# A change to a kernel

A Trainium2 kernel in raw Bass. Each change is traced through the code before it is run; then its result is given, and at the end why.

## The inputs

The reference program's inputs, by name, type and shape:

~~~text
x: float32 [32, 128, 128]
ctx_1024: float32 [32, 128, 128]
L0_xattn_Wq: float32 [128, 128]
L0_xattn_Wk: float32 [128, 128]
L0_xattn_Wv: float32 [128, 128]
L0_xattn_Wo: float32 [128, 128]
L0_ffn_norm_weight: float32 [128]
L0_ffn_router_w: float32 [8, 128]
L0_ffn_sw1: float32 [128, 512]
L0_ffn_sb1: float32 [512]
L0_ffn_sw2: float32 [512, 128]
L0_ffn_sb2: float32 [128]
L0_ffn_ew1: float32 [8, 128, 512]
L0_ffn_eb1: float32 [8, 512]
L0_ffn_ew2: float32 [8, 512, 128]
L0_ffn_eb2: float32 [8, 128]
L1_xattn_w_q: float32 [128, 128]
L1_xattn_w_k: float32 [128, 128]
L1_xattn_w_v: float32 [128, 128]
L1_xattn_w_o: float32 [128, 128]
L1_ffn_Wg: float32 [8, 128]
L1_ffn_ln_scale: float32 [8, 128]
L1_ffn_ln_bias: float32 [8, 128]
L1_ffn_W1: float32 [8, 128, 32]
L1_ffn_b1: float32 [8, 32]
L1_ffn_W2: float32 [8, 32, 128]
L1_ffn_b2: float32 [8, 128]
~~~

## The kernel

This version passes the check below. Parts that the changes do not touch are left out, as marked.

~~~python
from contextlib import ExitStack
import numpy as np
import concourse.bass as bass
from concourse import mybir
P = 128
B = 32
H, D = 16, 8
BLK = 8
GB = 4
G = B // GB
GT = GB * P
E0, HID = 8, 512
# ... lines 13 to 15 left out
SLOTS = 3
# ... lines 17 to 19 left out
Q_TERMS = (0, 0, 0, 1, 1, 2)
K_TERMS = (0, 1, 2, 0, 1, 0)
STACK_ROWS = 16 * len(Q_TERMS)
# ... lines 23 to 33 left out
EPS_LN, EPS_RMS, EPS_TOP = 1e-5, 1e-8, 1e-6
# ... lines 35 to 41 left out
def wait(eng, sem, value):
    if not (isinstance(value, int) and value <= 0):
        eng.wait_ge(sem, value)
# ... lines 45 to 54 left out
class Kernel:
# ... lines 56 to 59 left out
    def sb(self, name, shape, dtype=F32):
        return self.ctx.enter_context(self.nc.sbuf_tensor(name, shape, dtype))
    def sem(self, name):
        self.open_sems.append(self.nc.alloc_semaphore(name=name))
        return self.open_sems[-1]
# ... lines 65 to 71 left out
        for sem, value in counts:
            wait(eng, sem, value)
    def sems(self, prefix, names):
        return {n: self.sem(f"{prefix}_{n}") for n in names.split()}
# ... lines 76 to 91 left out
            self.head_rows = self.sb("head_rows", [P, 2, BLK, P], BF16)
# ... lines 93 to 99 left out
            self.half = self.sb("half", [P, 8])
            self.zero = self.sb("zero", [P, 1])
# ... lines 102 to 109 left out
    def consts(self):
        nc = self.nc
        done = self.const_done = nc.alloc_semaphore(name="const_done")
        ii = self.sb("iota_int", [P, 8], mybir.dt.int32)
        with nc.Block() as block:
            @block.gpsimd
            def _(pool):
# ... lines 117 to 122 left out
                nc.gpsimd.tensor_copy(self.ident16[:], self.ident[:]).then_inc(done, 1)
                nc.gpsimd.tensor_copy(self.iota8[:], ii[:]).then_inc(done, 1)
                nc.gpsimd.memset(self.half[:], -0.5).then_inc(done, 1)
                nc.gpsimd.memset(self.zero[:], 0.0).then_inc(done, 1)
                nc.gpsimd.memset(self.zeros[:], 0.0).then_inc(done, 1)
                nc.gpsimd.memset(self.slots[:], 0).then_inc(done, 1)
    def make_head_rows(self, pool, done, part):
        nc = self.nc
        if part == 0:
            nc.gpsimd.memset(self.head_rows[:], 0.0).then_inc(done, 1)
        pool.wait_ge(done, 1 + part)
        nc.gpsimd.affine_select(out=self.head_rows[:], in_=self.head_rows[:], compare_op=ALU.not_equal, fill=1.0,
                                base=-STACK_ROWS - BLK * part, pattern=[[-2 * BLK, 2], [-1, BLK], [0, P]],
                                channel_multiplier=1).then_inc(done, 1)
    def transpose_in(self, pe, bank, src, **kw):
        for j in range(GB):
            last = self.nc.tensor.transpose(self.psum[:, bank, j * P:(j + 1) * P], src[:, j * P:(j + 1) * P],
                                            self.ident[:])
        return last
# ... lines 142 to 157 stand in the diff
            v_all = sb("v", [P, B, P])
            parts = [sb(f"{n}_parts", [P, 2, 3, GT], BF16) for n in "qk"]
            q_stack = sb("q_stack", [P, SLOTS, BLK * GT], BF16)
            k_stack = sb("k_stack", [P, 2, SLOTS, BLK * GT], BF16)
            bn = sb("bn", [P, GB, 6])
            mv = sb("mv", [P, GB, 2])
            veps = sb("veps", [P, GB])
            rstd = sb("rstd", [P, GB])
            negmax = sb("negmax", [P, 2, 2, BLK])
            nm_cols = sb("nm_cols", [P, 2, P], BF16)
            nm_parts = nm_cols[:, :, STACK_ROWS:P].rearrange("p r (a n b) -> p r a n b", a=2, n=2)
            v_st = sb("v_st", [P, 2, 2 * V_HALF])
            v_par = v_st[:].rearrange("p r (n x) -> p r n x", n=2)[:, :, :, 0:BLK * V_COLS]
            v_heads = v_par.rearrange("p r n (m c) -> p r n m c", c=V_COLS)
            u = sb("u", [P, 2, P])
            rden = sb("rden", [P, BLK, 2])
# ... lines 174 to 176 left out
            t2 = [sb(f"t2_{n}", [P, GT]) for n in "qk"] if rope else None
            rot = [sb(f"rot_{n}", [P, GT]) for n in "qk"] if rope else None
            rest = [sb(f"rest_{n}", [P, GT]) for n in "qk"]
            w_q, w_qs, w_k, w_ks, w_v, w_o = (self.attn_w[:, n] for n in range(6))
            weights = ((w_q, w_qs), (w_k, w_ks))
# ... lines 182 to 192 stand in the diff
            y_heads = y[:].rearrange("p (n m d) -> p m n d", n=2, m=BLK)
            qk = "qk"
            def four(ap):
                return ap.rearrange("p (b t) -> p b t", b=GB)
            def at(t, offset, first=0):
                g, j = (t - offset) // GB + 2, (t - offset) % GB
                return g if j == first and 0 <= g < G else None
            def ring(g):
                return g % SLOTS, g // SLOTS + 1
            with nc.Block() as block:
                @block.sync
                def _(sp):
                    def load_c(g):
                        wait(sp, s["c_tr"], g - 1)
                        sp.dma_start(four(self.c_in[:, g % 2]), self.ins["ctx"][:, bass.ts(g, GB)],
                                     ).then_inc(c_in[g % 2], 16)
                    if l == 0:
                        sp.dma_start(self.x[:, 0:GB], self.ins["x"][:, 0:GB]).then_inc(x_in[0], 16)
                    load_c(0)
                    sp.dma_start(self.attn_w[:], self.ins[f"attn_w{l}"]).then_inc(s["w_in"], 16)
                    if rope:
                        sp.dma_start(self.rope_t[:], self.ins["rope"]).then_inc(s["w_in"], 16)
                    load_c(1)
                    if l == 0:
                        for g in range(1, G):
                            sp.dma_start(self.x[:, bass.ts(g, GB)], self.ins["x"][:, bass.ts(g, GB)],
                                         ).then_inc(x_in[g], 16)
                    def stack(g, w, part):
# ... lines 221 to 227 stand in the diff
                                continue
                            src = parts[w][:, g % 2, part]
                            if w == 0:
                                sp.dma_start(q_stack[16 * t:16 * t + 16, slot], src).then_inc(stacked[slot], 16)
                            else:
                                for par in range(2):
                                    r0 = 16 * t + 8 * par
                                    sp.dma_start(k_stack[r0:r0 + 8, par, slot], src[64 * par:64 * par + 64],
                                                 ).then_inc(stacked[slot], 16)
# ... lines 237 to 243 left out
                def _(pool):
# ... lines 245 to 247 left out
                    nc.gpsimd.memset(nm_cols[:], 0.0).then_inc(s["nm_zero"], 1)
                    nc.gpsimd.memset(v_st[:], 0.0).then_inc(s["v_zero"], 1)
                    pool.wait_ge(s["v_zero"], 1)
                    pool.wait_ge(s["nm_zero"], 1)
                    for r in range(2):
                        nc.gpsimd.memset(v_heads[:, r, :, :, D:D + 1], 1.0).then_inc(s["v_st"], 1)
                    def gather(b):
                        wait(pool, s["routed"], b - YG + 1)
                        for n in range(2):
                            pool.indirect_dma_start(yg[:, b % YG, n], None, self.ys[:],
# ... lines 258 to 264 stand in the diff
                        nc.gpsimd.tensor_tensor(rstd[:], veps[:], self.half[:, 0:GB], ALU.pow).then_inc(s["rstd"], 1)
                    def rotate(w, g):
                        n = qk[w]
                        pool.wait_ge(s["t1_" + n], g + 1)
                        pool.wait_ge(s["t2_" + n], g + 1)
                        nc.gpsimd.tensor_tensor(rot[w][:], rot[w][:], t2[w][:], ALU.add).then_inc(s["rot_" + n], 1)
                    def remainder(w, g):
                        n = qk[w]
                        pool.wait_ge(s["high_" + n], g + 1)
                        wait(pool, s["low_" + n], g)
                        nc.gpsimd.tensor_tensor(rest[w][:], rot[w][:], parts[w][:, g % 2, 0], ALU.subtract,
                                                ).then_inc(s["rest_" + n], 1)
                    def low(w, g):
                        n = qk[w]
                        pool.wait_ge(s["mid_" + n], g + 1)
                        nc.gpsimd.tensor_tensor(parts[w][:, g % 2, 2], rest[w][:], parts[w][:, g % 2, 1], ALU.subtract,
                                                ).then_inc(s["low_" + n], 1)
                    def values(b):
                        pool.wait_ge(s["v_out"], b // GB + 1)
                        if b == 0:
                            pool.wait_ge(s["v_st"], 2)
                        wait(pool, s["pv"], 2 * (b - 1))
                        nc.gpsimd.tensor_copy(v_heads[:, b % 2, :, :, 0:D],
                                              v_all[:, b].rearrange("p (n m d) -> p n m d", n=2, d=D),
                                              ).then_inc(s["v_st"], 1)
                    def split(b):
                        r = b % 2
                        pool.wait_ge(s["negmax"], 4 * b + 4)
                        wait(pool, s["nm_tr"], b - 1)
                        nc.gpsimd.tensor_copy(nm_parts[:, r, :, 0], negmax[:, r]).then_inc(s["split_high"], 1)
# ... lines 295 to 345 stand in the diff
                        act.wait_ge(s["rest_" + n], g + 1)
                        nc.scalar.activation(parts[w][:, g % 2, 1], rest[w][:], ACT.Copy).then_inc(s["mid_" + n], 1)
                    def exp(unit, b):
                        n = 2 * b + unit
# ... lines 350 to 356 stand in the diff
                        wait(act, s["u_tr"], b)
                        nc.scalar.activation(u[:].rearrange("p a t -> p (a t)"), ps[:, PV_BANK, 0:2 * P], ACT.Copy,
                                             ).then_inc(s["u_out"], 1)
                    def copy_nm(b):
                        act.wait_ge(s["nm_tr"], b + 1)
                        wait(act, s["p2"], 2 * (b - SLOTS * GB) + 2)
                        rows = q_stack[STACK_ROWS:P, b // GB % SLOTS].rearrange(
                            "p (b j t) -> p b j t", b=BLK, j=GB)[:, :, b % GB]
                        nc.scalar.activation(rows, nm_psum[STACK_ROWS:P].unsqueeze(1).to_broadcast(
                            [MAX_ROWS, BLK, P]), ACT.Copy).then_inc(s["nm_out"], 1)
                    def copy_yT(b):
# ... lines 368 to 401 stand in the diff
                        if l == 0 and t >= 0 and t % GB == 1 and t < B:
                            rows = self.xs[:].rearrange("(c p) d -> p c d", p=P)
                            act.dma_start(rows[:, bass.ts(t // GB, n)], self.zeros[:].unsqueeze(1).to_broadcast([P, n, P]),
# ... lines 405 to 413 stand in the diff
                            rows = k_stack[STACK_ROWS:P, par, slot].rearrange("p (b j t) -> p b j t", b=BLK, j=GB)
                            nc.vector.tensor_copy(rows, self.head_rows[STACK_ROWS:P, par].unsqueeze(2).to_broadcast(
                                [P - STACK_ROWS, BLK, GB, P])).then_inc(s["zeroed"], 1)
                    def routed(b):
                        dve.wait_ge(gathered[b % YG], 32 * (b // YG + 1))
                        nc.vector.scalar_tensor_tensor(self.x[:, b], yg[:, b % YG, 0], self.gates[:, b, 0:1],
                                                       self.x[:, b], ALU.mult, ALU.add).then_inc(s["routed0"], 1)
                    def routed_second(b):
# ... lines 422 to 448 stand in the diff
                            last = nc.vector.tensor_scalar(self.xn[:, j * P:(j + 1) * P], self.x[:, GB * g + j],
                                                           mv[:, j, 0:1], rstd[:, j:j + 1], ALU.subtract, ALU.mult)
# ... lines 451 to 473 stand in the diff
                            wait(dve, s["split"], b - 1)
                        nc.vector.tensor_reduce(negmax[:, b % 2, :, 2 * unit:2 * unit + 2].rearrange("p n b -> p b n"),
                                                ps[:, P1_BANK + unit % 2].rearrange("p (b n t) -> p b n t", b=2, n=2),
                                                AX, ALU.max, negate=True).then_inc(s["negmax"], 1)
                    def add_x(b):
                        dve.wait_ge(s["o_mm"], b + 1)
                        nc.vector.tensor_tensor(self.x[:, b], ps[:, TAIL_BANK, 2 * P:3 * P], self.x[:, b], ALU.add,
                                                ).then_inc(s["x_add"], 1)
                    def normalise(b):
                        dve.wait_ge(s["u_tr"], b + 1)
                        nc.vector.reciprocal(rden[:], sums[:, :, :, D]).then_inc(s["den"], 1)
                        dve.wait_ge(s["den"], b + 1)
                        wait(dve, s["y_tr"], b)
# ... lines 487 to 563 stand in the diff
                        c0 = blk * GT + b % GB * P
                        return q_stack[0:rows, b // GB % SLOTS, c0:c0 + P]
                    def k_cols(b, blk, rows, par):
                        c0 = blk * GT + b % GB * P
                        return k_stack[0:rows, par, b // GB % SLOTS, c0:c0 + P]
                    def p1(b, unit):
                        wait(pe, s["negmax"], 4 * b + unit - 1)
                        for j in range(2):
                            blk = 2 * unit + j
                            last = nc.tensor.matmul(ps[:, P1_BANK + unit % 2, 2 * j * P:2 * (j + 1) * P],
                                                    q_cols(b, blk, STACK_ROWS), k_cols(b, blk, STACK_ROWS, slice(0, 2)),
                                                    start=True, stop=True)
# ... lines 576 to 586 stand in the diff
                        if half == 0:
                            pe.wait_ge(s["v_st"], b + 3)
                            wait(pe, s["u_out"], b)
                            if b + 1 < B:
                                pe.wait_ge(s["nm_out"], b + 2)
                        pe.wait_ge(s["exps"], 2 * b + half + 1)
# ... lines 593 to 598 left out
                        last.then_inc(s["pv"], 1)
                    def transpose_nm(b):
                        pe.wait_ge(s["split"], b + 1)
                        wait(pe, s["u_out"], b - 1)
                        nc.tensor.transpose(nm_psum, nm_cols[:, b % 2], self.ident16[:]).then_inc(s["nm_tr"], 1)
                    def output(b):
                        pe.wait_ge(s["yT"], b + 1)
                        nc.tensor.matmul(ps[:, TAIL_BANK, 2 * P:3 * P], yT[:], w_o, start=True, stop=True
                                         ).then_inc(s["o_mm"], 1)
                    def transpose_u(b):
                        pe.wait_ge(s["u_out"], b + 1)
                        wait(pe, s["x_add"], b)
                        for n in range(2):
                            last = nc.tensor.transpose(ps[:, TAIL_BANK, bass.ts(n, P)], u[:, n], self.ident[:])
                        last.then_inc(s["u_tr"], 1)
                    def transpose_y(b):
                        pe.wait_ge(s["y"], b + 1)
# ... lines 616 to 663 stand in the diff
                        if 0 <= t - 3 < B:
                            transpose_y(t - 3)
    def ffn0(self):
        nc, ps = self.nc, self.psum
        s = self.sems("f0", """small_in b2_rows sel tri iota b1_tr b2_tr b1_out b2_out b_hi b_rest b_mid b_low rows_zero
# ... lines 669 to 672 left out
        chunk_in = [self.sem(f"f0_chunk_in{r}") for r in range(CHUNKS_IN)]
        stored = [self.sem(f"f0_stored{r}") for r in range(CHUNKS_OUT)]
        experts_in = [self.sem(f"f0_experts_in{r}") for r in range(2)]
        UP_BANK, OUT_BANK, T_BANK, MISC_BANK, PFX_BANK = 0, 4, 5, 6, 7
        U_BANKS, H_BANKS, X_BANKS, A_BANKS = (0, 1), (2, 3), (5, 6), (4, 7)
# ... lines 678 to 680 left out
        xn = self.x_norm
        xT, outT = self.temp[:, 0:2], self.temp[:, 2]
        with ExitStack() as local:
            def sb(name, shape, dtype=F32):
                return local.enter_context(nc.sbuf_tensor(f"f0_{name}", shape, dtype))
# ... lines 686 to 698 left out
            bn = sb("bn", [P, 2, GB, 6])
            mv = sb("mv", [P, B, 2])
            veps = sb("veps", [P, B])
# ... lines 702 to 721 left out
            after = sb("after", [1, NSLOT, E0 - 1], BF16)
            blockf = sb("blockf", [1, NSLOT])
            block_of = sb("block_of", [1, NSLOT], U32)
            w_in = sb("w_in", [P, 2, 2, HID])
# ... lines 726 to 745 left out
            with nc.Block() as block:
# ... lines 747 to 827 left out
                def _(act):
# ... lines 829 to 846 left out
                    def high(g, hb):
                        act.wait_ge(s["relu"], HB * g + hb + 1)
                        wait(act, s["down"], HB * (g - 1) + hb + 1)
                        nc.scalar.activation(h_hi[:, hb], hid[:, hb], ACT.Copy).then_inc(s["h_hi"], 1)
# ... lines 851 to 904 left out
                def _(dve):
                    def statistics(g):
                        for j in range(GB):
                            last = nc.vector.bn_stats(bn[:, g % 2, j], self.x[:, GB * g + j])
                        last.then_inc(s["stats"], 1)
                        dve.wait_ge(s["stats"], g + 1)
                        for j in range(GB):
                            last = nc.vector.bn_aggr(mv[:, GB * g + j], bn[:, g % 2, j])
                        last.then_inc(s["mv"], 1)
                    def norm(g):
# ... lines 915 to 1020 left out
                        nc.vector.tensor_copy(self.slots[:], slotf[:]).then_inc(s["slot"], 1)
# ... lines 1022 to 1085 left out
                def _(pe):
# ... lines 1087 to 1163 left out
                    def block_up(k):
                        e = experts[k] = pe.value_load(block_of[0:1, k:k + 1], min_val=0, max_val=E0 - 1)
                        bank = ps[:, U_BANKS[k % 2]]
# ... lines 1167 to 1181 left out
                    def block_down(k):
                        e = experts.pop(k)
                        bank = ps[:, A_BANKS[k % 2]]
# ... lines 1185 to 1210 left out
    def ffn1(self):
        nc, ps = self.nc, self.psum
# ... lines 1213 to 1219 left out
        with ExitStack() as local:
            def sb(name, shape, dtype=F32):
                return local.enter_context(nc.sbuf_tensor(f"f1_{name}", shape, dtype))
# ... lines 1223 to 1233 left out
            bn = sb("bn", [P, 2, GB, 6])
            mv = sb("mv", [P, 2, GB, 2])
            veps = sb("veps", [P, 2, GB])
            rstd = sb("rstd", [P, 2, GB])
# ... lines 1238 to 1248 left out
            with nc.Block() as block:
# ... lines 1250 to 1306 left out
                def _(dve):
                    def statistics(g, which, src, stats, mvs, ready):
# ... lines 1309 to 1315 left out
                    def norm(g, which, src, dst, mvs, ready, read, done):
# ... lines 1317 to 1498 left out
~~~

## The check

Each version is built for the chip and then run in the instruction-level simulator with its race detector on. The run must end, and the outputs must be finite and agree with the reference within bounds. A version can fail by a data race, a semaphore race, a deadlock, NaN or inf, wrong values, a read of memory that it has not written, or a refusal by the build. The simulator fills memory that was never written with NaN and refuses most reads of bytes that still belong to an earlier tile.

## Change 1, to the kernel above

~~~diff
--- before.py
+++ after.py
@@ -142,16 +142,21 @@
     def attention(self, l):
         nc, ps = self.nc, self.psum
         rope = l == 0
-        s = self.sems(f"a{l}", """w_in stats mv veps rstd xn xn_tr c_tr xT cT mm_q mms_q mm_k mms_k v_mm
+        s = self.sems(f"a{l}", """w_in stats mv veps rstd xn xn_tr c_tr xT cT mm_q mm_k v_mm
             t1_q t2_q rot_q t1_k t2_k rot_k high_q high_k rest_q rest_k mid_q mid_k low_q low_k v_out
-            slot_ready zeroed head_rows p1 negmax nm_zero split_high split nm_tr nm_out
+            zeroed head_rows p1 negmax nm_zero split_high split nm_tr nm_out
             p2 exps v_zero v_st pv u_out u_tr den y y_tr yT o_mm x_add routed0 routed""")
         x_in = [self.sem(f"a{l}_x_in{g}") for g in range(G)]
         c_in = [self.sem(f"a{l}_c_in{r}") for r in range(2)]
         stacked = [self.sem(f"a{l}_stacked{r}") for r in range(SLOTS)]
         gathered = [self.sem(f"a{l}_gathered{r}") for r in range(YG)]
-        X_AT, V_AT, K_AT, Q_AT = (0, 3, 1, 2) if rope else (2, 1, 1, 3)
-        FIRST = -14
+        cleared = [self.sem(f"a{l}_cleared{r}") for r in range(SLOTS)]
+        C_AT, V_AT, K_AT, Q_AT, X_AT = (-4, -1, -2, 0, -2) if rope else (-4, -1, -3, 2, 1)
+        STAT_AT, NORM_AT = (-9, -4) if rope else (-6, -1)
+        HIGH_AT = (2, 2) if rope else (0, 0)
+        MID_AT = (3, 3) if rope else (1, 3)
+        GATHER = 16
+        FIRST = -17
         with ExitStack() as local:
             def sb(name, shape, dtype=F32):
                 return local.enter_context(nc.sbuf_tensor(f"a{l}_{name}", shape, dtype))
@@ -182,11 +187,7 @@
             cos4 = self.rope_t[:, 0:1].to_broadcast([P, GB, P])
             sin4 = self.rope_t[:, 1:2].to_broadcast([P, GB, P])
             pt = self.temp[:].rearrange("p (r a) n -> p r (a n)", r=2).rearrange("p r (a b t) -> p r a b t", a=2, b=4)
-            P1_BANK, P2_BANK, PV_BANK, TAIL_BANK = 0, 2, 6, 7
-            A_BANK, B_BANK = 0, 1
-            K_BANK, KS_BANK = (A_BANK, B_BANK) if rope else (B_BANK, None)
-            Q_BANK, QS_BANK = (A_BANK, B_BANK) if rope else (B_BANK, None)
-            X_BANK = B_BANK if rope else A_BANK
+            P1_BANK, P2_BANK, A_BANK, B_BANK, PV_BANK, TAIL_BANK = 0, 2, 4, 5, 6, 7
             nm_psum = ps[:, PV_BANK].bitcast(BF16)[:, 4 * P:5 * P]
             sums = ps[:, TAIL_BANK, 0:2 * P].rearrange("p (m c) -> p m c", c=32)[:, :, 0:V_COLS].rearrange(
                 "p m (n d) -> p m n d", n=2)
@@ -221,7 +222,7 @@
                         slot = g % SLOTS
                         sp.wait_ge(s[("high_", "mid_", "low_")[part] + qk[w]], g + 1)
                         if part == 0 and w == 1:
-                            sp.wait_ge(s["slot_ready"], min(g, SLOTS - 1) + 1)
+                            sp.wait_ge(cleared[slot], 1)
                             wait(sp, s["p2"], 2 * GB * (g - SLOTS + 1))
                         for t in range(len(Q_TERMS)):
                             if (Q_TERMS, K_TERMS)[w][t] != part:
@@ -258,7 +259,7 @@
                                                     bass.IndirectOffsetOnAxis(self.slots[:, b, n:n + 1], 0),
                                                     ).then_inc(gathered[b % YG], 16)
                     def inverse_std(g):
-                        pool.wait_ge(s["mv"], 2 * g + 2)
+                        pool.wait_ge(s["mv"], GB * (g + 1))
                         nc.gpsimd.tensor_scalar(veps[:], mv[:, :, 1], EPS_LN, None, ALU.add).then_inc(s["veps"], 1)
                         pool.wait_ge(s["veps"], g + 1)
                         wait(pool, s["xn"], 2 * g)
@@ -295,51 +296,47 @@
                         pool.wait_ge(s["split_high"], b + 1)
                         nc.gpsimd.tensor_tensor(nm_parts[:, r, :, 1], negmax[:, r], nm_parts[:, r, :, 0],
                                                 ALU.subtract).then_inc(s["split"], 1)
-                    for t in range(FIRST, B + 1):
+                    for t in range(FIRST, B + 2):
                         if 0 <= t - 1 < B:
-                            values(t - 1)
-                        g = at(t, X_AT - 3)
+                            split(t - 1)
+                        if 0 <= t - 2 < B:
+                            values(t - 2)
+                        for w, offset in ((1, K_AT), (0, Q_AT)):
+                            g = at(t, offset + 1)
+                            if rope and g is not None:
+                                rotate(w, g)
+                            g = at(t, offset + HIGH_AT[w])
+                            if rope and g is not None:
+                                remainder(w, g)
+                            g = at(t, offset + MID_AT[w])
+                            if g is not None:
+                                low(w, g)
+                        g = at(t, STAT_AT + 3)
                         if g is not None:
                             inverse_std(g)
-                        if rope:
-                            for w, offset in ((0, Q_AT), (1, K_AT)):
-                                g = at(t, offset)
-                                if g is not None:
-                                    rotate(w, g)
-                        if rope:
-                            for w, offset in ((1, K_AT + 1), (0, Q_AT + 1)):
-                                g = at(t, offset)
-                                if g is not None:
-                                    remainder(w, g)
-                        for w, offset in ((0, Q_AT + (2 if rope else 1)), (1, K_AT + (2 if rope else 1))):
-                            g = at(t, offset)
-                            if g is not None:
-                                low(w, g)
-                        if l == 1 and 0 <= t + 14 < B:
-                            gather(t + 14)
-                        if 0 <= t < B:
-                            split(t)
+                        if l == 1 and 0 <= t + GATHER < B:
+                            gather(t + GATHER)
                 @block.scalar
                 def _(act):
                     def copy_c(g):
                         act.wait_ge(s["c_tr"], g + 1)
                         wait(act, s["v_mm"], g - 1)
-                        wait(act, s["mms_k" if rope else "mm_k"], g - 1)
-                        nc.scalar.activation(self.cT[:, g % 2], ps[:, A_BANK], ACT.Copy).then_inc(s["cT"], 1)
+                        wait(act, s["mm_k"], (2 if rope else 1) * (g - 1))
+                        nc.scalar.activation(self.cT[:, g % 2], ps[:, B_BANK], ACT.Copy).then_inc(s["cT"], 1)
                     def copy_x(g):
                         act.wait_ge(s["xn_tr"], g + 1)
-                        wait(act, s["mms_q" if rope else "mm_q"], g - 1)
-                        nc.scalar.activation(self.xT[:, g % 2], ps[:, X_BANK], ACT.Copy).then_inc(s["xT"], 1)
+                        wait(act, s["mm_q"], (2 if rope else 1) * (g - 1))
+                        nc.scalar.activation(self.xT[:, g % 2], ps[:, B_BANK], ACT.Copy).then_inc(s["xT"], 1)
                     def copy_v(g):
                         act.wait_ge(s["v_mm"], g + 1)
-                        nc.scalar.activation(v_all[:, bass.ts(g, GB)], four(ps[:, A_BANK]), ACT.Copy).then_inc(s["v_out"], 1)
+                        nc.scalar.activation(v_all[:, bass.ts(g, GB)], four(ps[:, B_BANK]), ACT.Copy).then_inc(s["v_out"], 1)
                     def high(w, g):
                         n = qk[w]
                         act.wait_ge(s[("rot_" if rope else "mm_") + n], g + 1)
                         if g >= 2:
                             slot, turns = ring(g - 2)
                             act.wait_ge(stacked[slot], 16 * STACKS * turns)
-                        nc.scalar.activation(parts[w][:, g % 2, 0], rot[w][:] if rope else ps[:, (Q_BANK, K_BANK)[w]],
+                        nc.scalar.activation(parts[w][:, g % 2, 0], rot[w][:] if rope else ps[:, A_BANK],
                                              ACT.Copy).then_inc(s["high_" + n], 1)
                     def middle(w, g):
                         n = qk[w]
@@ -350,7 +347,7 @@
                         act.wait_ge(s["p2"], n + 1)
                         wait(act, s["pv"], n - 1)
                         nc.scalar.activation(pt[:, unit].rearrange("p a b t -> p (a b t)"),
-                                             ps[:, P2_BANK + 2 * unit:P2_BANK + 2 * unit + 2].rearrange("p a n -> p (a n)"),
+                                             ps[:, P2_BANK:P2_BANK + 2].rearrange("p a n -> p (a n)"),
                                              ACT.Exp, scale=SCALE).then_inc(s["exps"], 1)
                     def copy_u(b):
                         act.wait_ge(s["pv"], 2 * b + 2)
@@ -368,34 +365,30 @@
                         act.wait_ge(s["y_tr"], b + 1)
                         wait(act, s["o_mm"], b)
                         nc.scalar.activation(yT[:], ps[:, TAIL_BANK, 0:P], ACT.Copy).then_inc(s["yT"], 1)
+                    for slot in range(1, SLOTS):
+                        words = k_stack[0:STACK_ROWS, :, slot].bitcast(F32)
+                        nc.scalar.activation(words, self.zero[0:STACK_ROWS].unsqueeze(1).to_broadcast(
+                            [STACK_ROWS, 2, BLK * GT // 2]), ACT.Copy).then_inc(cleared[slot], 1)
                     for t in range(FIRST, B + 3):
+                        for w, offset in ((1, K_AT), (0, Q_AT)):
+                            g = at(t, offset + HIGH_AT[w])
+                            if g is not None:
+                                high(w, g)
+                            g = at(t, offset + MID_AT[w])
+                            if g is not None:
+                                middle(w, g)
                         if 0 <= t - 3 < B:
                             copy_u(t - 3)
-                        pieces = [(copy_c, 0), (copy_x, X_AT)]
-                        if V_AT < K_AT or not rope:
-                            pieces.append((copy_v, V_AT))
-                        for piece, offset in pieces:
-                            g = at(t, offset)
-                            if g is not None:
-                                piece(g)
-                        for w, offset in ((1, K_AT), (0, Q_AT)):
-                            g = at(t, offset + (1 if rope else 0))
-                            if g is not None:
-                                high(w, g)
-                        if rope:
-                            g = at(t, V_AT)
-                            if g is not None:
-                                copy_v(g)
-                        for w, offset in ((1, K_AT), (0, Q_AT)):
-                            g = at(t, offset + (2 if rope else 1))
-                            if g is not None:
-                                middle(w, g)
                         if 0 <= t - 2 < B:
                             exp(0, t - 2)
                         if 0 <= t - 1 < B:
                             copy_nm(t - 1)
                         if 0 <= t - 2 < B:
                             exp(1, t - 2)
+                        for piece, offset in ((copy_c, C_AT), (copy_v, V_AT), (copy_x, X_AT)):
+                            g = at(t, offset)
+                            if g is not None:
+                                piece(g)
                         if 0 <= t - 3 < B:
                             copy_yT(t - 3)
                         n = NSLOT * GB // B
@@ -405,9 +398,7 @@
                                           ).then_inc(self.cleared_rows, 16)
                 @block.vector
                 def _(dve):
-                    def prepare(slot):
-                        words = k_stack[0:STACK_ROWS, :, slot].bitcast(F32)
-                        nc.vector.memset(words, 0.0).then_inc(s["slot_ready"], 1)
+                    def head_columns(slot):
                         if l == 0:
                             dve.wait_ge(s["head_rows"], 3)
                         for par in range(2):
@@ -422,27 +413,21 @@
                         dve.wait_ge(s["routed0"], b + 1)
                         nc.vector.scalar_tensor_tensor(self.x[:, b], yg[:, b % YG, 1], self.gates[:, b, 1:2],
                                                        self.x[:, b], ALU.mult, ALU.add).then_inc(s["routed"], 1)
-                    def statistics(g, half):
-                        tiles = [2 * half, 2 * half + 1]
+                    def statistics(g, j):
+                        b = GB * g + j
                         if l == 0:
                             dve.wait_ge(x_in[g], 16)
                         else:
-                            for j in tiles:
-                                routed(GB * g + j)
-                            for j in tiles:
-                                routed_second(GB * g + j)
-                            dve.wait_ge(s["routed"], GB * g + 2 * half + 2)
-                        for j in tiles:
-                            last = nc.vector.bn_stats(bn[:, j], self.x[:, GB * g + j])
-                        last.then_inc(s["stats"], 1)
-                        dve.wait_ge(s["stats"], 2 * g + half + 1)
+                            routed(b)
+                            routed_second(b)
+                            dve.wait_ge(s["routed"], b + 1)
+                        nc.vector.bn_stats(bn[:, j], self.x[:, b]).then_inc(s["stats"], 1)
+                        dve.wait_ge(s["stats"], b + 1)
                         wait(dve, s["rstd"], g)
                         wait(dve, s["xn"], 2 * g)
-                        for j in tiles:
-                            last = nc.vector.bn_aggr(mv[:, j], bn[:, j])
-                        last.then_inc(s["mv"], 1)
+                        nc.vector.bn_aggr(mv[:, j], bn[:, j]).then_inc(s["mv"], 1)
                     def norm(g, half):
-                        dve.wait_ge(s["mv"], 2 * g + 2)
+                        dve.wait_ge(s["mv"], GB * (g + 1))
                         dve.wait_ge(s["rstd"], g + 1)
                         wait(dve, s["xn_tr"], g)
                         for j in (2 * half, 2 * half + 1):
@@ -451,23 +436,23 @@
                         last.then_inc(s["xn"], 1)
                     def rotate(w, g):
                         n = qk[w]
-                        dve.wait_ge(s["mm_" + n], g + 1)
+                        dve.wait_ge(s["mm_" + n], 2 * g + 1)
                         wait(dve, s["high_" + n], g)
                         wait(dve, s["rest_" + n], g)
-                        nc.vector.tensor_tensor(four(rot[w][:]), four(ps[:, (Q_BANK, K_BANK)[w]]), cos4, ALU.mult,
+                        nc.vector.tensor_tensor(four(rot[w][:]), four(ps[:, A_BANK]), cos4, ALU.mult,
                                                 ).then_inc(s["t1_" + n], 1)
-                        dve.wait_ge(s["mms_" + n], g + 1)
+                    def rotate_swapped(w, g):
+                        n = qk[w]
+                        dve.wait_ge(s["mm_" + n], 2 * g + 2)
                         wait(dve, s["rot_" + n], g)
-                        nc.vector.tensor_tensor(four(t2[w][:]), four(ps[:, (QS_BANK, KS_BANK)[w]]), sin4, ALU.mult,
+                        nc.vector.tensor_tensor(four(t2[w][:]), four(ps[:, A_BANK]), sin4, ALU.mult,
                                                 ).then_inc(s["t2_" + n], 1)
                     def remainder(w, g):
                         n = qk[w]
-                        if rope:
-                            dve.wait_ge(s["rot_" + n], g + 1)
                         dve.wait_ge(s["high_" + n], g + 1)
                         wait(dve, s["low_" + n], g)
-                        nc.vector.tensor_tensor(rest[w][:], rot[w][:] if rope else ps[:, (Q_BANK, K_BANK)[w]],
-                                                parts[w][:, g % 2, 0], ALU.subtract).then_inc(s["rest_" + n], 1)
+                        nc.vector.tensor_tensor(rest[w][:], ps[:, A_BANK], parts[w][:, g % 2, 0], ALU.subtract,
+                                                ).then_inc(s["rest_" + n], 1)
                     def maxima(b, unit):
                         dve.wait_ge(s["p1"], 4 * b + unit + 1)
                         if unit == 0:
@@ -487,77 +472,67 @@
                         nc.vector.tensor_tensor(y_heads, sums[:, :, :, 0:D], rden[:].unsqueeze(3).to_broadcast([P, BLK, 2, D]),
                                                 ALU.mult).then_inc(s["y"], 1)
                     nc.vector.memset(ps[:, PV_BANK], 0.0).then_inc(s["zeroed"], 1)
-                    prepare(0)
+                    nc.vector.memset(k_stack[0:STACK_ROWS, :, 0].bitcast(F32), 0.0).then_inc(cleared[0], 1)
+                    head_columns(0)
                     if rope:
                         dve.wait_ge(s["w_in"], 32)
                     for t in range(FIRST, B + 4):
+                        for j in range(GB):
+                            g = at(t, STAT_AT + j)
+                            if g is not None:
+                                statistics(g, j)
+                        for half in range(2):
+                            g = at(t, NORM_AT + half)
+                            if g is not None:
+                                norm(g, half)
+                        for w, offset in ((1, K_AT), (0, Q_AT)):
+                            g = at(t, offset)
+                            if g is not None:
+                                (rotate if rope else remainder)(w, g)
+                            g = at(t, offset + 1)
+                            if rope and g is not None:
+                                rotate_swapped(w, g)
+                        if 0 <= t - 4 < B:
+                            add_x(t - 4)
                         if 0 <= t < B:
                             maxima(t, 0)
                             maxima(t, 1)
-                        if rope:
-                            for w, offset in ((1, K_AT), (0, Q_AT)):
-                                g = at(t, offset)
-                                if g is not None:
-                                    rotate(w, g)
-                        else:
-                            for w, offset in ((1, K_AT), (0, Q_AT)):
-                                g = at(t, offset)
-                                if g is not None:
-                                    remainder(w, g)
-                        if 0 <= t - 4 < B:
-                            add_x(t - 4)
-                        if 0 <= t < B:
-                            maxima(t, 2)
                         if 0 <= t - 3 < B:
                             normalise(t - 3)
                         if 0 <= t < B:
+                            maxima(t, 2)
                             maxima(t, 3)
-                        for half in range(2):
-                            g = at(t, X_AT - 2 + half)
-                            if g is not None:
-                                norm(g, half)
-                            g = at(t, X_AT - 4 + half)
-                            if g is not None:
-                                statistics(g, half)
-                        if t in (-4, -3):
-                            prepare(t + 5)
+                        if t in (-12, -8):
+                            head_columns(t // 4 + 4)
                 @block.tensor
                 def _(pe):
-                    def free(t, bank):
-                        g = at(t, 0)
-                        if g is not None and bank == A_BANK:
-                            pe.wait_ge(s["cT"], g + 1)
-                        g = at(t, X_AT)
-                        if g is not None and bank == X_BANK:
-                            pe.wait_ge(s["xT"], g + 1)
-                        g = at(t, V_AT)
-                        if g is not None and bank == A_BANK:
-                            pe.wait_ge(s["v_out"], g + 1)
-                        for w, offset in ((0, Q_AT), (1, K_AT)):
+                    def a_free(t):
+                        for w, offset in ((1, K_AT), (0, Q_AT)):
                             g = at(t, offset)
-                            if g is not None and rope:
-                                pe.wait_ge(s[("t1_", "t2_")[bank] + qk[w]], g + 1)
-                            if g is not None and not rope and bank == B_BANK:
-                                pe.wait_ge(s["rest_" + qk[w]], g + 1)
+                            if g is not None:
+                                pe.wait_ge(s[("t1_" if rope else "rest_") + qk[w]], g + 1)
+                            g = at(t, offset + 1)
+                            if rope and g is not None:
+                                pe.wait_ge(s["t2_" + qk[w]], g + 1)
+                    def b_free(t):
+                        for done, offset in (("cT", C_AT), ("v_out", V_AT), ("xT", X_AT)):
+                            g = at(t, offset)
+                            if g is not None:
+                                pe.wait_ge(s[done], g + 1)
                     def transpose_c(g):
                         pe.wait_ge(c_in[g % 2], 16 * (g // 2 + 1))
-                        self.transpose_in(pe, A_BANK, self.c_in[:, g % 2]).then_inc(s["c_tr"], 1)
+                        self.transpose_in(pe, B_BANK, self.c_in[:, g % 2]).then_inc(s["c_tr"], 1)
                     def transpose_x(g):
                         pe.wait_ge(s["xn"], 2 * g + 2)
-                        self.transpose_in(pe, X_BANK, self.xn).then_inc(s["xn_tr"], 1)
-                    def product(w, g):
-                        n = qk[w]
+                        self.transpose_in(pe, B_BANK, self.xn).then_inc(s["xn_tr"], 1)
+                    def product(w, g, swapped):
                         pe.wait_ge(s[("xT", "cT")[w]], g + 1)
-                        rhs = (self.xT, self.cT)[w][:, g % 2]
-                        nc.tensor.matmul(ps[:, (Q_BANK, K_BANK)[w]], weights[w][0], rhs, start=True, stop=True,
-                                         ).then_inc(s["mm_" + n], 1)
-                        if rope:
-                            nc.tensor.matmul(ps[:, (QS_BANK, KS_BANK)[w]], weights[w][1], rhs, start=True, stop=True,
-                                             ).then_inc(s["mms_" + n], 1)
+                        nc.tensor.matmul(ps[:, A_BANK], weights[w][swapped], (self.xT, self.cT)[w][:, g % 2],
+                                         start=True, stop=True).then_inc(s["mm_" + qk[w]], 1)
                     def product_v(g):
                         pe.wait_ge(s["cT"], g + 1)
                         for j in range(GB):
-                            last = nc.tensor.matmul(ps[:, A_BANK, bass.ts(j, P)], self.cT[:, g % 2, bass.ts(j, P)], w_v,
+                            last = nc.tensor.matmul(ps[:, B_BANK, bass.ts(j, P)], self.cT[:, g % 2, bass.ts(j, P)], w_v,
                                                     start=True, stop=True)
                         last.then_inc(s["v_mm"], 1)
                     def q_cols(b, blk, rows):
@@ -576,11 +551,11 @@
                         last.then_inc(s["p1"], 1)
                     def p2(b, half):
                         pe.wait_ge(s["nm_out"], b + 1)
-                        wait(pe, s["exps"], 2 * (b - 1) + half + 1)
+                        wait(pe, s["exps"], 2 * b + half)
                         for par in range(2):
                             for j in range(4):
                                 blk = 4 * half + j
-                                last = nc.tensor.matmul(ps[:, P2_BANK + 2 * half + par, bass.ts(j, P)],
+                                last = nc.tensor.matmul(ps[:, P2_BANK + par, bass.ts(j, P)],
                                                         k_cols(b, blk, P, par), q_cols(b, blk, P), start=True, stop=True)
                         last.then_inc(s["p2"], 1)
                     def pv(b, half):
@@ -616,48 +591,41 @@
                         nc.tensor.transpose(ps[:, TAIL_BANK, 0:P], y[:], self.ident[:]).then_inc(s["y_tr"], 1)
                     pe.wait_ge(s["w_in"], 32 if rope else 16)
                     for t in range(FIRST, B + 4):
+                        for w, offset in ((1, K_AT), (0, Q_AT)):
+                            for swapped in range(2 if rope else 1):
+                                g = at(t, offset + swapped)
+                                if g is not None:
+                                    for back in range(1, GB):
+                                        a_free(t - back)
+                                    product(w, g, swapped)
+                        if 0 <= t - 3 < B:
+                            pv(t - 3, 1)
+                        if 0 <= t - 2 < B:
+                            if t == 2:
+                                pe.wait_ge(s["zeroed"], 1 + 2 * SLOTS)
+                            p2(t - 2, 0)
+                        if 0 <= t - 4 < B:
+                            output(t - 4)
                         if 0 <= t < B:
                             if t % GB == 0:
                                 slot, turns = ring(t // GB)
                                 pe.wait_ge(stacked[slot], 16 * STACKS * turns)
-                            if t == 0:
-                                free(-1, 0)
                             p1(t, 0)
-                            if t == 0:
-                                free(-1, 1)
                             p1(t, 1)
-                        if 0 <= t - 3 < B:
-                            pv(t - 3, 1)
-                        if t < 0:
-                            free(t - 1, 0)
-                            free(t - 1, 1)
-                        else:
-                            wait(pe, s["negmax"], 4 * min(t, B - 1) + 2)
-                        for piece, offset in ((transpose_c, 0), (transpose_x, X_AT), (product_v, V_AT)):
+                        if 0 <= t - 1 < B:
+                            transpose_nm(t - 1)
+                        for piece, offset in ((transpose_c, C_AT), (product_v, V_AT), (transpose_x, X_AT)):
                             g = at(t, offset)
                             if g is not None:
+                                for back in range(1, GB):
+                                    b_free(t - back)
                                 piece(g)
-                        for w, offset in ((1, K_AT), (0, Q_AT)):
-                            g = at(t, offset)
-                            if g is not None:
-                                product(w, g)
-                        if 0 <= t - 2 < B:
-                            if t == 2:
-                                pe.wait_ge(s["zeroed"], 1 + 2 * SLOTS)
-                            p2(t - 2, 0)
-                        if 0 <= t - 1 < B:
-                            transpose_nm(t - 1)
-                        if 0 <= t - 4 < B:
-                            output(t - 4)
+                        if 0 <= t - 3 < B:
+                            transpose_u(t - 3)
                         if 0 <= t - 2 < B:
                             p2(t - 2, 1)
                         if 0 <= t < B:
-                            free(t, 0)
                             p1(t, 2)
-                        if 0 <= t - 3 < B:
-                            transpose_u(t - 3)
-                        if 0 <= t < B:
-                            free(t, 1)
                             p1(t, 3)
                         if 0 <= t - 2 < B:
                             pv(t - 2, 0)
~~~

### Trace

1. Hunks in order.
 - Semaphores: `mms_q`, `mms_k`, `slot_ready` go; `cleared[0..2]` come; new offsets, FIRST -17.
 - Banks: P1 0-1, P2 2-3, A 4, B 5, PV 6, TAIL 7; P2 shrinks from four banks to two.
 - sync `stack`: waits `cleared[slot]` >= 1.
 - Pool: `mv` counts GB per group; loop reordered, split at t-1, values at t-2, end B+2, GATHER 16.
 - ACT: copies use B_BANK; `high` reads A_BANK; ACT clears slots 1 and 2; loop reordered.
 - DVE: statistics per tile, rotation in two parts, maxima regrouped.
 - PE: `a_free`/`b_free`, products one at a time, p2 waits changed, loop reordered.

2. `at(t, offset)` gives g = (t-offset)//4+2 when (t-offset)%4 == 0, so group g of a piece runs at t = offset+4(g-2). Layer 0 (rope), g=0: C -12, V -9, K product -10 and swapped -9, Q -8 and -7, X -10, norm -12 and -11, statistics -17..-14, inverse_std -14. Layer 1: C -12, V -9, K -11, Q -6, X -7, norm -9,-8, statistics -14..-11, inverse_std -11. FIRST=-17 covers the earliest, the rope statistics at -17.

3. A_BANK order, rope: modulo 4 the phases are K 2, Ks 3, Q 0, Qs 1. Each product calls `a_free(t - back)` for back 1..3, so Ks at -9 waits for t1_k of -10; Q at -8 for t2_k; Qs at -7 for t1_q; K at -6 for t2_q at -7. DVE `rotate` waits `mm_k >= 2g+1`, `rotate_swapped` 2g+2. All four users are ordered. At layer 1: K phase 1, Q phase 2; Q of t=-6 (g=0) looks back to -7, K g=1, and waits `rest_k` 2. K at -3 looks back to -6 (back 3) and waits rest_q 1. `high` also reads A_BANK; `rest` waits `high`, so rest covers both reads.

4. B_BANK, rope: C 0, V 3, X 2: distinct phases. Transpose_x at -10 looks back to -12 (cT g=0); V at -9 looks back to -10 (xT) and -12; C at -8 to -9 (v_out) and -10. Layer 1: C 0, V 3, X 1; X at -7 waits cT of -8 and v_out of -9. Each has its previous user inside three trips, so the bank is closed.

5. cT is double-buffered: copy_c(g) waits v_mm g-1 and mm_k 2(g-1) (rope), which is products of groups up to g-2. c_in load g waits c_tr >= g-1. xT likewise. `xn` is single: norm waits `xn_tr >= g`. mv/bn: bn_stats(j) of group g overwrites bn[j] read by bn_aggr of g-1 on the same engine. The next statistics already passed `dve.wait_ge(s["stats"], b + 1)`, but not `mv`. `norm(g-1)` waits `mv >= 4g`. Rope: norm(g-1) at -12+4(g-1), statistics(g) at -17+4g = -13+4(g-1), so stats(g,0) precedes norm(g-1). bn_stats(g,0) writes bn[:,0]; bn_aggr(g-1,0) was three statistics calls earlier. Is there a wait? Within statistics(g,0), the wait for rstd g comes after bn_stats. For j=1.. of group g-1, later stats increments carry no bn_aggr ordering except queue completion. Is DVE in-order retirement with `stats >= b` seen by DVE: bn_stats b-1 was issued after bn_aggr b-2. A WAR on one engine: the older instruction is issued first. The old code had the same shape: bn_stats(g, half) after bn_aggr. The read by bn_aggr(g-1,0) is likely complete by then, since DVE has passed the `stats` wait for a bn_stats issued after it.

6. mv WAR: bn_aggr(g,0) waits rstd >= g and xn >= 2g before writing mv. xn 2g needs norm(g-1, both) done. In program order at rope: statistics(g,0) at t=-17+4g, norm(g-1,1) at -11+4(g-1) = -15+4g. For g=1: statistics(1,0) at t=-13 waits `xn >= 2`, while norm(0,0) and norm(0,1) run at t=-12 and -11 on the same DVE queue, later. `NORM_AT` is -4: group g at t = -4+4(g-2) = -12+4g; half 1 at -11+4g. STAT_AT -9: group g at -17+4g, so group 1 starts at -13. The wait is on its own engine's later instruction. Does `wait` skip it? It skips only for value <= 0, and 2g = 2.7. Checked against the passing code: there X_AT=0 for rope, statistics of group g ran at -12+4g and -11+4g, norm of g at -10+4g and -9+4g. Statistics(1,0) at -8 came after norm(0,1) at -9, so `xn >= 2` was reachable. The new spacing spreads statistics over four trips and starts norm five trips after the first, so the next group's first tile falls one trip before norm(0,0).

8. DVE by hand, layer 0.
 - t=-17..-14: statistics(0,0..3); waits `rstd >= 0` and `xn >= 0` are skipped; mv reaches 4.
 - Pool at t=-14 runs inverse_std(0): `mv >= 4` holds, `xn >= 0` skipped, rstd reaches 1.
 - t=-13: at(-13,-9) gives (-4)//4+2 = 1, remainder 0, so statistics(1,0). x_in[1] arrives, bn_stats runs, stats reaches 5, `rstd >= 1` holds, then `wait(dve, s["xn"], 2 * g)` asks for xn >= 2.
 - At t=-13 norm has at(-13,-4) = remainder 3 and at(-13,-3) = remainder 2: nothing yet. xn is 0.
 - Its only incrementer is `last.then_inc(s["xn"], 1)` in `norm`, on DVE, at -12 and -11, behind the blocked wait.
 The VectorE queue is strict FIFO by the Trainium skill's PSUM page, so nothing later overtakes. DVE stops for ever.

9. Could another engine raise xn? Every printed increment is in `norm`; the semaphore is fresh per layer (`a{l}` prefix). Layer 1 has the same shape: statistics(1,0) at -10, norm(0,0) at -9, norm(0,1) at -8.

10. Earlier stopping points? The new ACT clear takes `self.zero`, [P,1], broadcast to [96, 2, 2048], into bf16 words viewed as fp32: BLK*GT/2 = 8*512/2 = 2048 matches. Output and input are SBUF, legal for ScalarE. DVE's `head_columns(0)` touches partitions 96..127, apart from the clear of rows 0..95, and waits head_rows on layer 0. x_in[1] is loaded by sync after load_c(1), whose `c_tr >= 0` is skipped, so it does arrive.

11. Remaining places, briefly. P2 now uses two banks: p2(b,0) waits exps 2b, p2(b,1) waits 2b+1, so each half waits for the previous exp, reachable since exp(0) only needs p2 and pv. Pool's split at t-1 waits negmax 4b+4, filled by DVE at trip b. These places lie beyond the stop.

12. Weighing: the new names each have a writer, both shared banks are guarded, and no access made before t=-13 looks unordered. The self-wait in statistics(1,0) is met on every schedule: DVE waits for xn >= 2 that only its own later norm(0, half) can give. PE's transpose_x(0), waiting xn >= 2, starves after it, and so does the rest. The forecast is a deadlock in layer 0's attention.

Verdict before the run: it deadlocks (chance of passing: 3 in 100).

### Result

The version deadlocked.

~~~text
DeadlockException: Deadlock detected!
simulate(): machine quiescent with 26 timeline(s) still parked — deadlock:
  core 0 I-1391: parked on SemWait { wait: SyncWait { sync_type: semaphore, id: 108, ant_name: Some("a0_xn"), wait_mode: sem_ge_imm, wait_value: Some(2), wait_reg: None }, receive_overhead_ns: 7 }
  core 0 I-2265: parked on SemWait { wait: SyncWait { sync_type: semaphore, id: 108, ant_name: Some("a0_xn"), wait_mode: sem_ge_imm, wait_value: Some(2), wait_reg: None }, receive_overhead_ns: 29 }
  core 0 I-331: parked on SemWait { wait: SyncWait { sync_type: semaphore, id: 105, ant_name: Some("a0_mv"), wait_mode: sem_ge_imm, wait_value: Some(8), wait_reg: None }, receive_overhead_ns: 35 }
  core 0 I-751: parked on SemWait { wait: SyncWait { sync_type: semaphore, id: 109, ant_name: Some("a0_xn_tr"), wait_mode: sem_ge_imm, wait_value: Some(1), wait_reg: None }, receive_overhead_ns: 8 }
[cut]
~~~

## Trying a fix

Step 8 found it: I-1391's `a0_xn` >= 2 is `statistics(1, 0)` before `norm(0, half)`. I-2265 fits starved `transpose_x(0)`; `mv` 8 and `xn_tr` 1 follow; the rest is cut. The early statistics need a second `mv` slot, in both layers.

~~~diff
--- before.py
+++ after.py
@@ -166,5 +166,5 @@
             k_stack = sb("k_stack", [P, 2, SLOTS, BLK * GT], BF16)
             bn = sb("bn", [P, GB, 6])
-            mv = sb("mv", [P, GB, 2])
+            mv = sb("mv", [P, 2, GB, 2])
             veps = sb("veps", [P, GB])
             rstd = sb("rstd", [P, GB])
@@ -261,5 +261,5 @@
                     def inverse_std(g):
                         pool.wait_ge(s["mv"], GB * (g + 1))
-                        nc.gpsimd.tensor_scalar(veps[:], mv[:, :, 1], EPS_LN, None, ALU.add).then_inc(s["veps"], 1)
+                        nc.gpsimd.tensor_scalar(veps[:], mv[:, g % 2, :, 1], EPS_LN, None, ALU.add).then_inc(s["veps"], 1)
                         pool.wait_ge(s["veps"], g + 1)
                         wait(pool, s["xn"], 2 * g)
@@ -422,9 +422,10 @@
                             routed_second(b)
                             dve.wait_ge(s["routed"], b + 1)
+                        wait(dve, s["mv"], b)
                         nc.vector.bn_stats(bn[:, j], self.x[:, b]).then_inc(s["stats"], 1)
                         dve.wait_ge(s["stats"], b + 1)
                         wait(dve, s["rstd"], g)
-                        wait(dve, s["xn"], 2 * g)
-                        nc.vector.bn_aggr(mv[:, j], bn[:, j]).then_inc(s["mv"], 1)
+                        wait(dve, s["xn"], 2 * (g - 1))
+                        nc.vector.bn_aggr(mv[:, g % 2, j], bn[:, j]).then_inc(s["mv"], 1)
                     def norm(g, half):
                         dve.wait_ge(s["mv"], GB * (g + 1))
@@ -433,5 +434,5 @@
                         for j in (2 * half, 2 * half + 1):
                             last = nc.vector.tensor_scalar(self.xn[:, j * P:(j + 1) * P], self.x[:, GB * g + j],
-                                                           mv[:, j, 0:1], rstd[:, j:j + 1], ALU.subtract, ALU.mult)
+                                                           mv[:, g % 2, j, 0:1], rstd[:, j:j + 1], ALU.subtract, ALU.mult)
                         last.then_inc(s["xn"], 1)
                     def rotate(w, g):
~~~

Group g reuses the slot of g-2, whose second `norm` stands two trips earlier, so xn >= 2(g-1) is reachable in both layers. The retained `rstd` wait holds mv increments behind Pool's counted wait; the added `mv` wait chains aggregates and guards `bn`. The slot costs 32 bytes per partition. The larger risk is hidden: left-out lines place later `load_c` calls, and c is now consumed four trips earlier, which could expose another deadlock or race. Chance of passing: 66 in 100.

The patched version passed the check.

The pass bears out the self-wait as the fault behind the deadlock. It does not show that this was the only fault, because the patch also adds a wait for `mv` before `bn_stats`. The patched version was not run on a chip. The second `mv` slot and `xn` >= 2(g-1) cure the fault and keep the change's offsets. No run tested whether the added `wait(dve, s["mv"], b)` is needed. The feared `load_c` placement was a guess at left-out lines and did no harm here.

## Why change 1 failed

A wait on an in-order queue can be met by that queue's own work only if the increment is issued before it; the VectorE queue is strict FIFO (Trainium skill, PSUM page). Before the change, norm(0,1) ran at t=-9 and statistics(1,0) at -8, which protected the same wait. On a chip the wait cannot be met either, a cause that the skill's hang page lists, so it would hang too (not run).

The trace in hindsight. The forecast was right, and by the true cause. Step 6 raised the self-wait; step 8 decided it by placing the two stages in trips.

Step 6 is false in "2g = 2.7": g is 1, so the value is 2, as step 8 uses and the message prints. Step 5 miscounts: bn_aggr(g-1,0) lies four statistics calls before bn_stats(g,0), not three. Its "same shape" is false too: in the old order norm(g-1), with its wait for `mv`, stood between the two. Whether the overwrite of `bn` is safe without such a wait stays open, since the patched version adds one.

Step 9's claim covers printed increments only. The deadlock settled that `a0_xn` stayed below 2, but not the bank, clear and p2 checks of steps 3, 4, 10 and 11. The patched version leaves those lines as they were and passed, which bears these checks out in the simulator.

To carry over. When stages of a software pipeline on one in-order queue are re-spaced, recompute for every group whose waits are not skipped, the second group first, whether each wait on that queue's own work has its increment issued earlier on the queue. If a stage's write now comes before the previous group's consumer, either put the write back behind that consumer, or give the buffer another copy and move the wait back one group.
